# Separate scratch outputs for the router-weight match of the four early expert units on the Vector engine

A Trainium2 kernel in raw Bass, reviewed for correctness before it was run.

## The reference

~~~python
import numpy as np
import jax
import jax.numpy as jnp
def _softmax(x, axis=-1):
    return jax.nn.softmax(x, axis=axis)
def _gelu(x):
    return jax.nn.gelu(x, approximate=True)
def _silu(x):
    return jax.nn.silu(x)
def _sigmoid(x):
    return jax.nn.sigmoid(x)
def _layernorm(x, axis=-1, eps=1e-05):
    m = jnp.mean(x, axis=axis, keepdims=True)
    v = jnp.var(x, axis=axis, keepdims=True)
    return (x - m) / jnp.sqrt(v + eps)
def _scatter_add(tgt, idx, src, axis=0):
    return tgt.at[idx].add(src)
def _segment_sum(src, seg, n):
    return jax.ops.segment_sum(src, seg, n)
kernel_name = 'mk_gnn_ffn_d1_gnn_r32_8581ef'
def setup_inputs(seed: int=0):
    np.random.seed(seed)
    _w = jnp.asarray
    def _rec_inputs():
        import jax
        import jax.numpy as jnp
        _gk = jax.random.key(seed)
        x = -0.0003713 + 1 * jax.random.normal(jax.random.fold_in(_gk, 1), (3125, 256), jnp.float32)
        src = jax.random.randint(jax.random.fold_in(_gk, 2), (50000,), 0, 3125, jnp.int32)
        dst = jax.random.randint(jax.random.fold_in(_gk, 3), (50000,), 0, 3125, jnp.int32)
        _o = jnp.argsort(dst, stable=True)
        src = src[_o]
        dst = dst[_o]
        return (x, src, dst)
    x, src, dst = _rec_inputs()
    def _L0_gnn_setup():
        import jax, jax.numpy as jnp
        import numpy as np
        N = 50000
        E = 12500
        D_IN = 256
        D_HID = 256
        D_OUT = 256
        def _sage_conv(x, edge_index, W_l, W_r, b):
            src, dst = (edge_index[0], edge_index[1])
            msgs = x[src]
            agg_sum = jax.ops.segment_sum(msgs, dst, num_segments=x.shape[0])
            deg = jax.ops.segment_sum(jnp.ones((edge_index.shape[1],), x.dtype), dst, num_segments=x.shape[0])
            agg = agg_sum / jnp.maximum(deg, 1.0)[:, None]
            return agg @ W_l + x @ W_r + b
        key = jax.random.key(seed)
        ks = jax.random.split(key, 8)
        x = jax.random.normal(ks[0], (N, D_IN), dtype=jnp.float32)
        edge_index = jax.random.randint(ks[1], (2, E), 0, N, dtype=jnp.int64)
        def glorot(k, fan_in, fan_out):
            lim = float(np.sqrt(6.0 / (fan_in + fan_out)))
            return jax.random.uniform(k, (fan_in, fan_out), jnp.float32, -lim, lim)
        return {'x': x, 'edge_index': edge_index, 'W1_l': glorot(ks[2], D_IN, D_HID), 'W1_r': glorot(ks[3], D_IN, D_HID), 'b1': jnp.zeros((D_HID,), jnp.float32), 'W2_l': glorot(ks[4], D_HID, D_OUT), 'W2_r': glorot(ks[5], D_HID, D_OUT), 'b2': jnp.zeros((D_OUT,), jnp.float32)}
    _L0_gnn_all = _L0_gnn_setup()
    _L0_gnn_in = {k: v for k, v in _L0_gnn_all.items() if k in ('W1_l', 'W1_r', 'b1', 'W2_l', 'W2_r', 'b2')}
    del _L0_gnn_all
    def _L0_ffn_setup():
        import jax, jax.numpy as jnp
        import numpy as np
        NUM_EXPERTS = 8
        TOP_K = 2
        B, S, D = (8, 256, 256)
        def _moe(tokens, router_w, w1, b1, w2, b2):
            N = tokens.shape[0]
            E = router_w.shape[0]
            logits = tokens.astype(jnp.float32) @ router_w.astype(jnp.float32).T
            probs = jax.nn.softmax(logits, axis=-1)
            rw, re = jax.lax.top_k(probs, TOP_K)
            if TOP_K > 1:
                rw = rw / jnp.maximum(rw.sum(-1, keepdims=True), 1e-12)
            rw = rw.astype(tokens.dtype)
            combine = jnp.zeros((N, E), tokens.dtype).at[jnp.arange(N)[:, None], re].set(rw)
            out = tokens
            for e in range(E):
                h = jax.nn.gelu(tokens @ w1[e] + b1[e], approximate=False)
                y = h @ w2[e] + b2[e]
                out = out + combine[:, e:e + 1] * y
            return out
        key = jax.random.key(seed)
        ks = jax.random.split(key, 4)
        scale = 1.0 / np.sqrt(D).astype(np.float32)
        return {'input_embeddings': jax.random.normal(ks[0], (B, S, D), jnp.float32), 'router_w': jax.random.normal(ks[1], (NUM_EXPERTS, D), jnp.float32) * scale, 'w1': jax.random.normal(ks[2], (NUM_EXPERTS, D, D), jnp.float32) * scale, 'b1': jnp.zeros((NUM_EXPERTS, D), jnp.float32), 'w2': jax.random.normal(ks[3], (NUM_EXPERTS, D, D), jnp.float32) * scale, 'b2': jnp.zeros((NUM_EXPERTS, D), jnp.float32)}
    _L0_ffn_all = _L0_ffn_setup()
    _L0_ffn_in = {k: v for k, v in _L0_ffn_all.items() if k in ('router_w', 'w1', 'b1', 'w2', 'b2')}
    del _L0_ffn_all
    return {'x': x, 'src': src, 'dst': dst, 'L0_gnn_W1_l': _L0_gnn_in['W1_l'], 'L0_gnn_W1_r': _L0_gnn_in['W1_r'], 'L0_gnn_b1': _L0_gnn_in['b1'], 'L0_gnn_W2_l': _L0_gnn_in['W2_l'], 'L0_gnn_W2_r': _L0_gnn_in['W2_r'], 'L0_gnn_b2': _L0_gnn_in['b2'], 'L0_ffn_router_w': _L0_ffn_in['router_w'], 'L0_ffn_w1': _L0_ffn_in['w1'], 'L0_ffn_b1': _L0_ffn_in['b1'], 'L0_ffn_w2': _L0_ffn_in['w2'], 'L0_ffn_b2': _L0_ffn_in['b2']}
def reference(x, src, dst, L0_gnn_W1_l, L0_gnn_W1_r, L0_gnn_b1, L0_gnn_W2_l, L0_gnn_W2_r, L0_gnn_b2, L0_ffn_router_w, L0_ffn_w1, L0_ffn_b1, L0_ffn_w2, L0_ffn_b2):
    import jax
    import jax.numpy as jnp
    def _L0_gnn_ref(x, edge_index, W1_l, W1_r, b1, W2_l, W2_r, b2):
        import jax, jax.numpy as jnp
        import numpy as np
        N = 50000
        E = 12500
        D_IN = 256
        D_HID = 256
        D_OUT = 256
        def _sage_conv(x, edge_index, W_l, W_r, b):
            src, dst = (edge_index[0], edge_index[1])
            msgs = x[src]
            agg_sum = jax.ops.segment_sum(msgs, dst, num_segments=x.shape[0])
            deg = jax.ops.segment_sum(jnp.ones((edge_index.shape[1],), x.dtype), dst, num_segments=x.shape[0])
            agg = agg_sum / jnp.maximum(deg, 1.0)[:, None]
            return agg @ W_l + x @ W_r + b
        h = _sage_conv(x, edge_index, W1_l, W1_r, b1)
        h = jax.nn.relu(h)
        out = _sage_conv(h, edge_index, W2_l, W2_r, b2)
        return out
    def _L0_ffn_ref(input_embeddings, router_w, w1, b1, w2, b2):
        import jax, jax.numpy as jnp
        import numpy as np
        NUM_EXPERTS = 8
        TOP_K = 2
        B, S, D = (8, 256, 256)
        def _moe(tokens, router_w, w1, b1, w2, b2):
            N = tokens.shape[0]
            E = router_w.shape[0]
            logits = tokens.astype(jnp.float32) @ router_w.astype(jnp.float32).T
            probs = jax.nn.softmax(logits, axis=-1)
            rw, re = jax.lax.top_k(probs, TOP_K)
            if TOP_K > 1:
                rw = rw / jnp.maximum(rw.sum(-1, keepdims=True), 1e-12)
            rw = rw.astype(tokens.dtype)
            combine = jnp.zeros((N, E), tokens.dtype).at[jnp.arange(N)[:, None], re].set(rw)
            out = tokens
            for e in range(E):
                h = jax.nn.gelu(tokens @ w1[e] + b1[e], approximate=False)
                y = h @ w2[e] + b2[e]
                out = out + combine[:, e:e + 1] * y
            return out
        b, s, d = input_embeddings.shape
        tokens = input_embeddings.reshape(b * s, d)
        return _moe(tokens, router_w, w1, b1, w2, b2).reshape(b, s, d)
    edge_index = jnp.stack([src, dst])
    x = x + _L0_gnn_ref(_layernorm(x, axis=-1), edge_index, L0_gnn_W1_l, L0_gnn_W1_r, L0_gnn_b1, L0_gnn_W2_l, L0_gnn_W2_r, L0_gnn_b2)
    x = x + _L0_ffn_ref(_layernorm(x, axis=-1)[None], L0_ffn_router_w, L0_ffn_w1, L0_ffn_b1, L0_ffn_w2, L0_ffn_b2)[0]
    return x
_drawn_inputs = setup_inputs
def setup_inputs(seed=0):
    import zlib
    import numpy as np
    out = dict(_drawn_inputs(seed))
    spreads = {'L0_gnn_b1': (0.0, 0.1),
     'L0_gnn_b2': (0.0, 0.1),
     'L0_ffn_b1': (0.0, 0.378),
     'L0_ffn_b2': (0.0, 0.1)}
    factors = {}
    for name, (base, spread) in spreads.items():
        noise = np.random.default_rng([zlib.crc32(name.encode()), seed]).standard_normal(out[name].shape)
        drawn = base * np.exp(spread * noise) if base else spread * noise
        out[name] = jnp.asarray(drawn.astype(out[name].dtype))
    for name, factor in factors.items():
        out[name] = (out[name] * factor).astype(out[name].dtype)
    return out
~~~

## The kernel before

This version failed with a data race:

~~~text
RaceCondition: Single-core race (core 0)
WRITE(adj) without proper synchronization with prior op WRITE(adj) which is DVE instruction #980, but this WRITE is only synchronized with DVE instructions through #978.
Prior Instruction I-3458 : DVE TensorScalarPtr out=[dt.float32@adj_set+14508:[[40500, 128], [1, 2]], dt.float32@adj_set+15170:[[40500, 128], [1, 1]]] in=[dt.float32@adj_set+4538:[[40500, 128], [1, 2]], dt.float32@onehots_set+1207:[[2024, 128], [1, 1]], dt.float32@adj_set+4536:[[40500, 128], [1, 2]]] op0=AluOpType.is_equal reverse0=False op1=AluOpType.mult reverse1=False apply_transpose=False is_tensor_scalar_addr=False is_scalar_tensor_tensor=True is_tensor_tensor_scan=False negate_second_output=False 
Current Instruction I-3466 : DVE TensorScalarPtr out=[dt.float32@adj_set+14508:[[40500, 128], [1, 2]], dt.float32@adj_set+15094:[[40500, 128], [1, 1]]] in=[dt.float32@adj_set+1298:[[40500, 128], [1, 2]], dt.float32@adj_set+17685:[[40500, 128], [1, 1]], dt.float32@adj_set+1296:[[40500, 128], [1, 2]]] op0=AluOpType.is_equal reverse0=False op1=AluOpType.mult reverse1=False apply_transpose=False is_tensor_scalar_addr=False is_scalar_tensor_tensor=True is_tensor_tensor_scan=False negate_second_output=False 
~~~

Parts that the change does not touch are left out, as marked.

~~~python
from contextlib import ExitStack
import concourse.bass as bass
from concourse import mybir
F32 = mybir.dt.float32
F16 = mybir.dt.float16
I32 = mybir.dt.int32
U32 = mybir.dt.uint32
ALU = mybir.AluOpType
ACT = mybir.ActivationFunctionType
AX = mybir.AxisListType
RMAX = bass.bass_isa.ReduceOp.max
P = 128
EPS = 1e-5
EXPONENT_AT = 23
def build(nc, x, src, dst, w1l, w1r, b1, w2l, w2r, b2, router_w, ew1, eb1, ew2, eb2, out):
    N, D = x.shape
    E = src.shape[0]
    KD = D // P
    NT = -(-N // P)
    LAST = N - (NT - 1) * P
    WD = 5
    KEYS = NT * WD
    GW = 8
    HALF = 2
    OF_BANK = 4
    NW = NT * P // WD
    NGROUP = NW // GW
    WPP = P
    NG = NW // WPP
    PARTS = ((0, 3), (3, NG))
    NEED = [-(-(t + 1) * P // (GW * WD)) for t in range(NT)]
    LEAD = 2
    FIRST_GROUPS = NEED[LEAD - 1]
    X_PARTS = ((0, 2), (2, 6), (6, 12), (12, 18), (18, NT - 1), (NT - 1, NT))
    LN_PARTS = ((0, 2), (2, 6), (6, 12), (12, 18), (18, NT))
    DEG_AT = 400
    RUN = 125
    FIRSTS = 4
    CHUNK = FIRSTS * RUN
    NCH = E // CHUNK
    ALL_COLS = 400
    ALL_ROWS = E // ALL_COLS
    AC = NT * P + GW * WD
    SPARE_AT = NT * P
    NE = router_w.shape[0]
    TOPK = 2
    BATCH = 4
    FIRST_OF = (0, 4, 8, 12, 16, 20, 23)
    NB = len(FIRST_OF)
    IN_BATCH = [b - a for a, b in zip(FIRST_OF, FIRST_OF[1:] + (NT,))]
    KEPT = 2 * BATCH
    LAST_AT = (NB - 1) * BATCH + IN_BATCH[-1] - 1
    SUMS = 4
    PAIR = 2 * P
    REGION = N + PAIR + (-(N + PAIR)) % 16
    MAX_PAIRS = (TOPK * N) // PAIR + NE
    UNITS = 4
    EARLY = tuple(range(NE - UNITS, NE))
    SEEN = 16
    MIN_ROUNDS = -(-(-(-TOPK * N // PAIR) - UNITS) // UNITS)
    MAX_ROUNDS = -(-MAX_PAIRS // UNITS)
    NTAB = UNITS * MAX_ROUNDS + 4
    MID_BATCH = 3
    XW = D + 8
    COEF, CHOSEN, NODE_ID = D, D + TOPK, D + 2 * TOPK
# ... lines 66 to 68 left out
    with ExitStack() as ctx:
        def sb(name, shape, dt):
            return ctx.enter_context(nc.sbuf_tensor(name, shape, dt))
        def sem(name):
            return ctx.enter_context(nc.semaphore(name))
        bank = [ctx.enter_context(nc.psum_tensor(f"bank{i}", [P, 512], F32)) for i in range(4, 8)]
        counts_ps = ctx.enter_context(nc.psum_tensor("counts_ps", [P, 4, 512], F32))
        z1_dram = nc.dram_tensor("z1_dram", (NT * P, D), F32, kind="Internal").ap()
        z2_dram = nc.dram_tensor("z2_dram", (NT * P, D), F32, kind="Internal").ap()
        y2_dram = nc.dram_tensor("y2_dram", (NT * P, 2 * D), F16, kind="Internal").ap()
        xs_dram = nc.dram_tensor("xs_dram", (NE * REGION + PAIR + TOPK * P, XW), F32, kind="Internal").ap()
# ... lines 80 to 114 left out
        STEP = 4
        STEPS = ALL_COLS // STEP
# ... lines 117 to 135 left out
        below = early([FIRSTS, NW], F16, NCH)
        wlo_i = early([NG], I32, WPP)
        wlo_m = early([NG], F32, WPP)
        row_f = early([NG], F32, WPP)
        row_u = early([NG], U32, WPP)
        crow = early([NG, RUN], I32, WPP)
        cless = early([NG, RUN], F32, WPP)
        start_f = early([NG], F32, WPP)
        start_u = early([NG], U32, WPP)
        cnt_f = early([NG], F32, WPP)
        run_d = early([NG, RUN], I32, WPP)
        run_s = early([NG, RUN], I32, WPP)
        rel = early([NG, RUN], F32, WPP)
        valid = early([NG, RUN], F32, WPP)
        inside = early([NG, RUN], F32, WPP)
        yx = y[:, :, :].bitcast(F32)
        blk_i = early([NG, RUN], I32, WPP)
        lo_i = early([NG, RUN], I32, WPP)
        key_f = early([NG, RUN], F32, WPP)
        key1 = early([NG, RUN], F32, WPP)
        lo1 = early([NG, RUN], F32, WPP)
        not_end = early([NG], F32, WPP)
        rel_t = early([NW], F16, RUN)
        deg_eq = early([NW, WD], F16, RUN)
        b1sq = early([D], F32)
        w2_early = early([KD, D], F32)
        wsq = [early([KD, D], F32) for _ in range(3)]
        ones = early([P], F32)
        minus_half = early([NT], F32)
        bn = early([NT, 6], F32)
        mv = early([NT, 2], F32)
        veps = early([NT], F32)
        nmean = early([NT], F32)
        oh_used = [0]
        def later(shape, dt, flat=onehots, used=oh_used):
            n = 1
            for d in shape:
                n *= d
            a = flat[:, used[0]:used[0] + 2 * n].bitcast(dt)
            used[0] += 2 * n
            if len(shape) == 2:
                a = a.rearrange("p (a b) -> p a b", b=shape[1])
            if len(shape) == 3:
                a = a.rearrange("p (a b c) -> p a b c", b=shape[1], c=shape[2])
            return a
        def later_h(shape):
            n = shape[0] if len(shape) == 1 else shape[0] * shape[1]
            a = onehots[:, oh_used[0]:oh_used[0] + n]
            oh_used[0] += n + n % 2
            return a if len(shape) == 1 else a.rearrange("p (a b) -> p a b", b=shape[1])
        tok = ([w_flat[:, k * XW:(k + 1) * XW] for k in range(2 * KD - 1)] + [lo_t[:, 0:2 * XW].bitcast(F32)]
               + [later([XW], F32) for _ in range(KEPT - 2 * KD)])
        pad_t = biases[:, 0:XW]
        meta = key_t[:, 2 * NTAB:2 * NTAB + 2 * NB * BATCH * (XW - D)].bitcast(F32).rearrange("p (t c) -> p t c", c=XW - D)
        uo = yo[:, :].bitcast(F32)
        tri = later_h([P])
        ones_h = later_h([P])
        rw_t = later([KD, NE], F32)
        iota_e = later([NE], F32)
        iota_ei = later([NE], I32)
        lg = later([BATCH, NE], F32)
        mx = later([BATCH, NE], F32)
        mix = later([BATCH, NE], U32)
        less = later([BATCH, NE], F32)
        ex = later([BATCH, NE], F32)
        pick = later([BATCH, TOPK], F32)
        mask = later([BATCH * TOPK, NE], F32)
        both = later_h([BATCH, NE])
        pairs_of = later_h([BATCH, NE])
        before = later_h([BATCH + 1, NE])
        esum = later([BATCH], F32)
        resum = later([BATCH], F32)
        prob = later([BATCH, TOPK], F32)
        base_e = later([NE], F32)
        pos = later([BATCH, NE], F32)
        posm = later([BATCH * TOPK, NE], F32)
        slot_f = later([BATCH * TOPK], F32)
        slots = later([NB * BATCH * TOPK], U32)
        node = later([NB * BATCH], F32)
        spare = later([TOPK], F32)
        mid_f = later([2, NE], F32)
        mid_i = later([2, NE], I32)
        mid = later([2, NE], F32)
        b1_t = later([KD, NE], F32)
        end_i = later([NE], I32)
        start_e = later([NE], F32)
        skip_e = later([NE], F32)
        full = later([UNITS + 1], F32)
        need_i = later([2], I32)
        assert oh_used[0] <= 2 * GW * (P + KEYS)
        FREE_TILES = 2 * KD * D // P
        ew2_sb, eb2_sb = (adj[:, n * NE:(n + 1) * NE, 0:2 * KD * D].bitcast(F32) for n in range(2))
        ew1_sb = adj[:, 2 * NE:3 * NE, 0:2 * KD * D].bitcast(F32)
        assert 3 * NE <= NT and KD == 2
        def ew(of, e, k):
            return of[:, bass.ds(e, 1), k * D:(k + 1) * D].rearrange("p a n -> p (a n)")
        moe_used = [2 * KD * D]
        def expert(shape, dt):
            n = 2
            for d in shape:
                n *= d
            if moe_used[0] % AC == 0:
                moe_used[0] += 2 * KD * D
            if moe_used[0] // AC != (moe_used[0] + n - 1) // AC:
                moe_used[0] = (moe_used[0] // AC + 1) * AC + 2 * KD * D
            assert moe_used[0] % AC + n <= AC
            return later(shape, dt, adj_flat, moe_used)
        def halves(a):
            return a.rearrange("p (h n) -> p h n", h=2)
        xe = [halves(expert([2 * XW], F32)) for _ in range(2)]
        xe_early = [halves(expert([2 * XW], F32)) for _ in EARLY]
        w1_of = [expert([KD, D], F32) for _ in range(2)]
        xe_t = [expert([KD * PAIR], F32) for _ in range(2)]
        ge_t = [expert([KD * PAIR], F32) for _ in range(2)]
        ysum = [halves(expert([2 * D], F32)) for _ in range(2)]
        ye = [halves(expert([2 * D], F32)) for _ in range(UNITS)]
        xt_ps = [counts_ps[:, s, :] for s in range(2)]
        hid_ps = [counts_ps[:, 2 + s, :] for s in range(2)]
        y_ps = [halves(bank[2 + s][:, :]) for s in range(2)]
        ids = [expert([2], U32) for _ in range(UNITS)]
        match = [[expert([TOPK], F32) for _ in range(2)] for _ in range(2)]
        tab_c = expert([2 * (NTAB + UNITS)], F32)
        tab_id = expert([2 * (NTAB + UNITS)], F32)
        cnt = expert([NE], F32)
        nt_i = expert([NE], I32)
        cum = [expert([NE], F32) for _ in range(4)]
        iota_j = key_t[:, 0:2 * NTAB].bitcast(I32)
        jf = expert([NTAB], F32)
        bound = expert([2 * NE], F32)
        weight = expert([2 * NE], F32)
        skip = expert([NE], F32)
        past = expert([2 * NE, NTAB], F32)
        landed = expert([2 * NE, NTAB], F32)
        skipped = expert([NE, NTAB], F32)
        tab_e = expert([NTAB], F32)
        tab_w = expert([NTAB], F32)
        tab_row = expert([NTAB], F32)
        tab_ef = expert([NTAB], F32)
        tab_ei = expert([NTAB], I32)
        tab_wi = expert([NTAB], I32)
        tab_ri = expert([NTAB], I32)
        nround_i = expert([2], I32)
        names = ["edges_in", "x_in", "w_in", "consts", "iota", "first_ge", "firsts", "chunk_ix", "start_ix",
                 "keys", "keys_tr", "onehot", "counted", "adj_in", "wsq", "wnorm", "wsum", "wroot", "scaled",
                 "var_in", "rstd_in", "normed", "nrm_tr", "nrm_t_in", "projected", "hi_in", "yz_in",
                 "agg", "z_in", "h_in", "y2_out", "zx_taken", "sums_free", "logits_in", "tok_free", "pad_ok",
                 "flag_in", "flag_all", "tri_in", "rw_in", "u_ready", "u_out", "logits", "top", "expd",
                 "masks", "prefix", "slots", "flag_out", "all_in", "all_free", "all_keys", "all_onehot",
                 "all_counted", "y_free", "z2_last", "all_window", "all_kept", "all_done", "deg_eq", "deg_counted", "all_degrees",
                 "held", "pool_held", "pool_step", "z1_in", "table", "ends", "padded", "zeros", "meta_in",
                 "ew_in", "b1_in", "xe_tr", "xe_t_in", "hid", "ge_in", "ye_ps", "ye_in",
                 "ysum_in", "rdeg_in", "w1_in", "filled", "need_in"]
        S = {n: sem(n) for n in names}
        for n in ("next_in", "wl_in", "wr_in", "w2_in", "b_in", "var1_in", "rstd1_in", "rel_in"):
            S[n] = sem(n)
        x1_in = [sem(f"x1_in{c}") for c in range(len(X_PARTS))]
        z_out = [sem(f"z_out{q}") for q in range(2)]
        DIRECT = 2
        CHUNKS = ((0, 5), (5, 10), (10, 15), (15, 20), (20, NT - DIRECT))
        NQ = len(CHUNKS)
        y2_in = [sem(f"y2_in{c}") for c in range(NQ)]
        chain = sem("dve_chain")
        chunk_in = [sem(f"chunk_in{q}") for q in range(2)]
        run_in = [sem(f"run_in{q}") for q in range(2)]
        scattered = [sem(f"scattered{q}") for q in range(2)]
        xe_in = [sem(f"xe_in{s}") for s in range(2)]
        ye_out = [sem(f"ye_out{u}") for u in range(UNITS)]
        early_in = [sem(f"early_in{u}") for u in range(UNITS)]
        block = ctx.enter_context(nc.Block(no_gpsimd_drain=True))
        runs_src = src[0:E].rearrange("(p c) -> p c", c=RUN)
        runs_dst = dst[0:E].rearrange("(p c) -> p c", c=RUN)
        chunks = dst.rearrange("(p c) -> p c", c=CHUNK)
        runs_of_dst = dst.rearrange("(p c) -> p c", c=RUN)
        nrm_of = (nrm[:, :], xt[:, :])
        nrm_t_of = (nrm_t[:, :], zi[:, :])
        z_of = (zt[:, :], yo[:, :].bitcast(F32))
        out_of = (bank[1], bank[3])
        turned_of = (bank[0], bank[2])
        sizes = [(hi - lo) * WPP for lo, hi in PARTS]
        key_at = (counts_ps[0:RUN, 0, 0:sizes[0]], counts_ps[0:RUN, 3, 0:sizes[1]])
        lo_at = (counts_ps[0:RUN, 1, 0:sizes[0]], counts_ps[0:RUN, 3, sizes[1]:2 * sizes[1]])
        rel_at = (counts_ps[0:RUN, 2, 0:sizes[0]], counts_ps[0:RUN, 2, 0:sizes[1]])
        def tile_rows(ap, t):
            return ap[bass.ds(t * P, P), :]
        def all_z1(engine):
            for q in range(2):
                engine.wait_ge(z_out[q], 16 * len(range(q, NT, 2)))
        def groups_of(t):
            return range(NEED[t + LEAD - 1], NEED[t + LEAD]) if t + LEAD < NT else range(0)
        def pad_experts(engine, of):
            engine.wait_ge(S["ends"], 1)
            engine.wait_ge(S["zeros"], 1)
            for e in of:
                end = engine.value_load(end_i[0:1, e:e + 1], min_val=e * REGION, max_val=e * REGION + N)
                engine.dma_start(xs_dram[bass.ds(end, PAIR), :].rearrange("(h p) n -> p h n", p=P),
                                 pad_t.rearrange("p (h n) -> p h n", h=1).to_broadcast((P, 2, XW))
                                 ).then_inc(S["padded"], 16)
        @block.sync
        def _(sp):
            def x_part(c):
                lo, hi = X_PARTS[c]
                sp.dma_start(yx[:, lo:hi, :], x[lo * P:hi * P, :].rearrange("(t p) n -> p t n", p=P)
                             ).then_inc(x1_in[c], 16)
            def weights(to, of, done):
                sp.dma_start(to, of.rearrange("(k p) n -> p k n", p=P)).then_inc(S[done], 16)
            x_part(0)
            sp.dma_start(dchunk, chunks).then_inc(S["edges_in"], 16)
            weights(w[:, :, 0:D], w1l, "wl_in")
            weights(w[:, :, D:2 * D], w1r, "wr_in")
            x_part(1)
            sp.dma_start(dnext[0:NCH - 1, 0:1], chunks[1:NCH, 0:1]).then_inc(S["next_in"], 16)
            weights(w2_early, w2l, "w2_in")
            for b, v in ((b1b, b1), (b2b, b2)):
                sp.dma_start(b[:, :], v.rearrange("(a n) -> a n", a=1).to_broadcast((P, D))).then_inc(S["b_in"], 16)
            for c in range(2, len(X_PARTS) - 1):
                x_part(c)
            sp.wait_ge(S["pad_ok"], 1)
            sp.dma_start(yx[0:LAST, NT - 1, :], x[(NT - 1) * P:N, :]).then_inc(x1_in[-1], 16)
            for t in range(NT):
                sp.wait_ge(S["z1_in"], t + 1)
                sp.dma_start(z1_dram[t * P:(t + 1) * P, :], z_of[t % 2]).then_inc(z_out[t % 2], 16)
# ... lines 357 to 416 left out
            for q in range(2):
# ... lines 418 to 420 left out
                sp.sem_inc(S["held"], 1)
            for u, e in enumerate(EARLY):
                sp.dma_start(xe_early[u], xs_dram[e * REGION:e * REGION + PAIR, :].rearrange("(h p) n -> p h n", p=P)
                             ).then_inc(early_in[u], 16)
# ... lines 425 to 457 left out
        def _(pool):
# ... lines 459 to 503 left out
            g.affine_select(out=spare, in_=spare, compare_op=ALU.is_ge, fill=0.0, base=-LAST,
                            pattern=[[0, TOPK]], channel_multiplier=1).then_inc(S["iota"], 1)
            g.iota(meta[:, :, NODE_ID - D:NODE_ID - D + 1], [[P, NB * BATCH], [0, 1]], base=0, channel_multiplier=1,
                   allow_small_or_imprecise_dtypes=True).then_inc(S["iota"], 1)
            g.affine_select(out=tri, in_=tri, compare_op=ALU.is_gt, fill=0.0, base=0,
# ... lines 509 to 595 left out
        def _(dve):
# ... lines 597 to 856 left out
            dve.wait_ge(S["iota"], 11)
            v.memset(pad_t[:, CHOSEN:NODE_ID], -1.0)
            v.tensor_scalar(pad_t[:, NODE_ID:NODE_ID + 1], meta[:, 0:1, NODE_ID - D:NODE_ID - D + 1]
                            .rearrange("p t c -> p (t c)"), float(NT * P), None, ALU.add).then_inc(S["zeros"], 1)
            link(v.tensor_copy(iota_e, iota_ei))
            link(v.tensor_scalar(base_e, iota_e, float(REGION), None, ALU.mult))
            link(v.tensor_scalar(start_e, iota_e, float(EARLY[0]), float(PAIR), ALU.is_ge, ALU.mult))
            link(v.tensor_tensor(start_e, start_e, base_e, ALU.add))
            link(v.tensor_scalar(skip_e, iota_e, float(EARLY[0] - 1), REGION / PAIR, ALU.is_equal, ALU.add))
            link(v.tensor_scalar(rdeg[:, :], rdeg[:, :], i2, None, ALU.mult))
            dve.sem_inc(S["sums_free"], 1)
# ... lines 868 to 899 left out
            def choose(j):
# ... lines 901 to 913 left out
                link(v.tensor_copy(pick, mix[:, :, 0:TOPK]))
                v.tensor_copy(meta[:, FIRST_OF[j]:FIRST_OF[j] + BATCH, CHOSEN - D:NODE_ID - D], pick)
                link(v.tensor_tensor(mask, iota_e.rearrange("p (a e) -> p a e", a=1).to_broadcast((P, BATCH * TOPK, NE)),
                                     each(pick.rearrange("p t k -> p (t k)"), NE), ALU.is_equal))
                by_rank = mask.rearrange("p (t k) e -> p t k e", k=TOPK)
# ... lines 919 to 931 left out
                link(v.reciprocal(resum, esum))
                v.tensor_tensor(meta[:, FIRST_OF[j]:FIRST_OF[j] + BATCH, COEF - D:CHOSEN - D], prob, each(resum, TOPK), ALU.mult)
            def place(j):
                dve.wait_ge(S["prefix"], j + 1)
                link(v.tensor_tensor(pos, bank[3][:, 0:BATCH * NE].rearrange("p (t e) -> p t e", e=NE),
                                     base_e.rearrange("p (a e) -> p a e", a=1).to_broadcast((P, BATCH, NE)), ALU.add))
                last = v.tensor_tensor(base_e, base_e, bank[3][:, BATCH * NE:(BATCH + 1) * NE], ALU.add)
                if j == NB - 1:
                    link(last)
                    v.tensor_copy(end_i, base_e).then_inc(S["ends"], 1)
                for k in range(TOPK):
                    last = v.tensor_tensor(posm.rearrange("p (t k) e -> p t k e", k=TOPK)[:, :, k, :],
                                           mask.rearrange("p (t k) e -> p t k e", k=TOPK)[:, :, k, :], pos, ALU.mult)
                link(last)
                for q in range(IN_BATCH[j]):
                    t = FIRST_OF[j] + q
                    v.tensor_copy(tok[t % KEPT][:, D:XW], meta[:, t:t + 1, :].rearrange("p t c -> p (t c)"))
                link(v.tensor_reduce(slot_f, posm, AX.X, ALU.add))
                if j == NB - 1:
                    at = (IN_BATCH[j] - 1) * TOPK
                    link(v.scalar_tensor_tensor(slot_f[:, at:at + TOPK], slot_f[:, at:at + TOPK], node[:, LAST_AT:LAST_AT + 1],
                                                spare, ALU.mult, ALU.add))
                v.tensor_copy(slots[:, FIRST_OF[j] * TOPK:(FIRST_OF[j] + BATCH) * TOPK], slot_f).then_inc(S["slots"], 1)
            for t in range(NT):
                x2_and_var(t)
                j = t // BATCH
                if t % BATCH == 2 and 0 < j < NB - 1:
                    place(j - 1)
                if t == NT - 1:
                    place(NB - 2)
                norm_and_sum(t)
                if t % BATCH == 0 and 0 < j < NB - 1:
                    choose(j - 1)
                if t % BATCH == 2 and 0 < j < NB - 1:
                    if j == MID_BATCH:
                        link(v.tensor_tensor(mid_f[:, 0, :], base_e, start_e, ALU.subtract))
                        v.tensor_scalar(mid_i[:, 0, :], mid_f[:, 0, :], 0.0, None, ALU.max)
                        link(v.tensor_scalar(mid_i[:, 1, :], mid_f[:, 0, :], 0.0, float(PAIR - 1), ALU.max, ALU.add))
                        link(v.tensor_scalar(mid_i, mid_i, PAIR.bit_length() - 1, None, ALU.logical_shift_right))
                        v.tensor_copy(mid, mid_i)
                if t == SEEN + 2:
                    link(v.tensor_tensor(full[:, 0:UNITS], base_e[:, EARLY[0]:], start_e[:, EARLY[0]:], ALU.is_ge))
                    link(v.tensor_reduce(full[:, UNITS:], full[:, 0:UNITS], AX.X, ALU.min))
                    for q in range(2):
                        whole = 16 * TOPK * len(range(q, NT, 2))
                        last = v.tensor_scalar(need_i[:, q:q + 1], full[:, UNITS:], float(16 * TOPK * SEEN // 2 - whole),
                                               float(whole), ALU.mult, ALU.add)
                    last.then_inc(S["need_in"], 1)
                if t == FIRST_OF[NB - 1]:
                    choose(NB - 2)
            choose(NB - 1)
            place(NB - 1)
            dve.wait_ge(S["agg"], 2 * NT)
            link(v.tensor_tensor(cnt, base_e, start_e, ALU.subtract))
            link(v.tensor_scalar(nt_i, cnt, 0.0, float(PAIR - 1), ALU.max, ALU.add))
            link(v.tensor_scalar(nt_i, nt_i, PAIR.bit_length() - 1, None, ALU.logical_shift_right))
            v.tensor_copy(jf, iota_j)
            link(v.tensor_copy(cum[0], nt_i))
            for n, d in enumerate((1, 2, 4)):
                v.tensor_copy(cum[n + 1][:, 0:d], cum[n][:, 0:d])
                link(v.tensor_tensor(cum[n + 1][:, d:NE], cum[n][:, d:NE], cum[n][:, 0:NE - d], ALU.add))
            total = cum[3][:, NE - 1:NE]
            v.tensor_copy(bound[:, 0:NE], cum[3])
            v.tensor_copy(bound[:, 2 * NE - 1:], total)
            v.tensor_tensor(bound[:, NE:2 * NE - 1], cum[3][:, 0:NE - 1], mid[:, 0, 1:NE], ALU.add)
            v.tensor_copy(weight[:, 0:NE], mid[:, 1, :])
            v.tensor_tensor(weight[:, NE:], cum[0], mid[:, 1, :], ALU.subtract)
            v.scalar_tensor_tensor(skip, cum[0], -1.0, skip_e, ALU.mult, ALU.add)
            link(v.tensor_scalar(nround_i[:, 1:2], total, float(UNITS - 1), None, ALU.add))
            def over(a, n):
                return a.rearrange("p (e a) -> p e a", a=1).to_broadcast((P, n, NTAB))
            link(v.tensor_tensor(past, jf.rearrange("p (a j) -> p a j", a=1).to_broadcast((P, 2 * NE, NTAB)),
                                 over(bound, 2 * NE), ALU.is_ge))
            v.tensor_reduce(tab_e, past[:, 0:NE, :].rearrange("p e j -> p j e"), AX.X, ALU.add)
            link(v.tensor_tensor(skipped, past[:, 0:NE, :], over(skip, NE), ALU.mult))
            v.tensor_reduce(tab_row, skipped.rearrange("p e j -> p j e"), AX.X, ALU.add)
            link(v.tensor_tensor(landed, past, over(weight, 2 * NE), ALU.mult))
            v.tensor_scalar(tab_ef, tab_e, float(NE - 1), None, ALU.min)
            link(v.tensor_reduce(tab_w, landed.rearrange("p e j -> p j e"), AX.X, ALU.add))
            link(v.tensor_tensor(tab_row, tab_row, jf, ALU.add))
            v.tensor_scalar(tab_ri, tab_row, float(PAIR), float(NE * REGION), ALU.mult, ALU.min)
            v.tensor_copy(tab_ei, tab_ef)
            v.tensor_copy(tab_wi, tab_w)
            v.tensor_scalar(nround_i[:, 0:1], nround_i[:, 1:2], UNITS.bit_length() - 1, None, ALU.logical_shift_right).then_inc(S["table"], 1)
            dve.wait_ge(S["ew_in"], 16 * 3 * NE)
            dve.wait_ge(S["table"], 1)
            rounds = dve.value_load(nround_i[0:1, 0:1], min_val=MIN_ROUNDS, max_val=MAX_ROUNDS)
            def keep_meta(i, s, arrived):
                dve.wait_ge(xe_in[s], arrived)
                v.tensor_copy(halves(tab_id[:, bass.ds(i * 2, 2)]), xe[s][:, :, NODE_ID:NODE_ID + 1])
                for h in range(2):
                    last = v.scalar_tensor_tensor(match[s][h], xe[s][:, h, CHOSEN:NODE_ID], tab_ef[:, bass.ds(i, 1)],
                                                  xe[s][:, h, COEF:CHOSEN], ALU.is_equal, ALU.mult,
                                                  accum_out=tab_c[:, bass.ds(i * 2 + h, 1)])
                last.then_inc(S["meta_in"], 1)
            def result(i, n, u):
                s = u % 2
                e = dve.value_load(tab_ei[0:1, bass.ds(i, 1)], min_val=0, max_val=NE - 1)
                dve.wait_ge(S["meta_in"], n * UNITS + (UNITS + u + 1))
                dve.wait_ge(ye_out[u], n * 32 + 64)
                dve.sem_inc(S["held"], 1)
                v.tensor_copy(ids[u], tab_id[:, bass.ds(i * 2, 2)])
                dve.wait_ge(S["ye_in"], n * (2 * UNITS) + (2 * UNITS + 2 * u + 2))
                dve.wait_ge(S["ye_ps"], n * UNITS + (UNITS + u + 1))
                v.tensor_tensor(ysum[s], y_ps[s], ew(eb2_sb, e, 0).rearrange("p (h n) -> p h n", h=1)
                                .to_broadcast((P, 2, D)), ALU.add).then_inc(S["ysum_in"], 1)
            def keep_w1(i, s):
                e = dve.value_load(tab_ei[0:1, bass.ds(i, 1)], min_val=0, max_val=NE - 1)
                v.tensor_copy(w1_of[s].rearrange("p k n -> p (k n)"),
                              ew1_sb[:, bass.ds(e, 1), :].rearrange("p a n -> p (a n)")).then_inc(S["w1_in"], 1)
            def early_result(u):
                e, at, rows_in = EARLY[u], 2 * (NTAB + u), xe_early[u]
                dve.wait_ge(early_in[u], 16)
                v.tensor_copy(ids[u], rows_in[:, :, NODE_ID:NODE_ID + 1].rearrange("p h a -> p (h a)"))
                for h in range(2):
                    last = v.scalar_tensor_tensor(match[u % 2][h], rows_in[:, h, CHOSEN:NODE_ID], iota_e[:, e:e + 1],
                                                  rows_in[:, h, COEF:CHOSEN], ALU.is_equal, ALU.mult,
                                                  accum_out=tab_c[:, at + h:at + h + 1])
                last.then_inc(S["meta_in"], 1)
                dve.wait_ge(S["meta_in"], u + 1)
                dve.wait_ge(S["ye_in"], 2 * u + 2)
                dve.wait_ge(S["ye_ps"], u + 1)
                v.tensor_tensor(ysum[u % 2], y_ps[u % 2], ew(eb2_sb, e, 0).rearrange("p (h n) -> p h n", h=1)
                                .to_broadcast((P, 2, D)), ALU.add).then_inc(S["ysum_in"], 1)
            early_result(0)
            early_result(1)
            keep_w1(0, 0)
            keep_w1(1, 1)
            early_result(2)
            keep_meta(0, 0, 16)
            early_result(3)
            keep_meta(1, 1, 16)
            dve.wait_ge(S["hid"], UNITS + 1)
            keep_w1(2, 0)
            keep_meta(2, 0, 32)
            with dve.Fori(0, rounds) as n:
                for u in range(UNITS):
                    result(n * UNITS + u, n, u)
                    keep_w1(n * UNITS + (u + 3), 1 - u % 2)
                    keep_meta(n * UNITS + (u + 3), 1 - u % 2, n * 32 + 16 * ((u + 3) // 2 + 1))
        @block.tensor
        def _(pe):
            te = nc.tensor
            pe.wait_ge(S["consts"], 2)
            def norms(q):
                for k in range(KD):
                    last = te.matmul(counts_ps[:, q, 0:D], ones, wsq[q][:, k, :], start=(k == 0), stop=(k == KD - 1))
                return last
            def turn(t):
                pe.wait_ge(S["normed"], t + 1)
                if t >= 2:
                    pe.wait_ge(S["nrm_t_in"], t - 1)
                for k in range(KD):
                    last = te.transpose(turned_of[t % 2][:, k * P:(k + 1) * P],
                                        nrm_of[t % 2][:, k * P:(k + 1) * P], ident[:, :])
                last.then_inc(S["nrm_tr"], 1)
            def project_x(t):
                pe.wait_ge(S["nrm_t_in"], t + 1)
                if t >= 2:
                    pe.wait_ge(S["yz_in"], t - 1)
                    pe.wait_ge(S["z1_in"], t - 1)
                for k in range(KD):
                    last = te.matmul(out_of[t % 2][:, :], nrm_t_of[t % 2][:, k * P:(k + 1) * P], w[:, k, :],
                                     start=(k == 0), stop=(k == KD - 1))
                last.then_inc(S["projected"], 1)
            def turn_keys(part):
                lo, hi = PARTS[part]
                pe.wait_ge(S["keys"], part + 1)
                if part == 1:
                    pe.wait_ge(S["rel_in"], 1)
                for to, a in ((rel_at[part], rel), (key_at[part], key1), (lo_at[part], lo1)):
                    for k in range(lo, hi):
                        last = te.transpose(to[:, (k - lo) * WPP:(k - lo + 1) * WPP], a[:, k, :], ident[:, :])
                last.then_inc(S["keys_tr"], 1)
            def first_chunks():
                pe.wait_ge(S["first_ge"], 1)
                for k in range(NG):
                    for j in range(FIRSTS):
                        last = te.matmul(counts_ps[0:WPP, 3, k:k + 1], below[:, j, k * WPP:(k + 1) * WPP],
                                         one_h[0:NCH, :], start=(j == 0), stop=(j == FIRSTS - 1))
                last.then_inc(S["firsts"], 1)
            def degrees():
                pe.wait_ge(S["deg_eq"], 1)
                pe.wait_ge(S["nrm_t_in"], 20)
                deg_flat = deg_eq.rearrange("p w d -> p (w d)")
                for t in range(NT):
                    last = te.matmul(bank[2][:, DEG_AT + t:DEG_AT + t + 1], deg_flat[:, t * P:(t + 1) * P], one_h[0:RUN, :],
                                     start=True, stop=True)
                last.then_inc(S["deg_counted"], 1)
            def counts(group):
                if group >= 2:
                    pe.wait_ge(S["adj_in"], group - 1)
                else:
                    pe.wait_ge(S["rel_in"], 2)
                group_counts(pe, group, group % 2)
            pe.wait_ge(S["iota"], 4)
            turn(0)
            pe.wait_ge(S["wsq"], 1)
            norms(0).then_inc(S["wnorm"], 1)
            turn(1)
            pe.wait_ge(S["wl_in"], 16)
            pe.wait_ge(S["wr_in"], 16)
            for t in range(NT):
                project_x(t)
                if t == 18:
                    degrees()
                if t == 0:
                    first_chunks()
                if t == 1:
                    turn(2)
                if 0 < t < NT - 2:
                    turn(t + 2)
                if t == 1:
                    pe.wait_ge(S["wsq"], 3)
                    norms(1)
                    norms(2).then_inc(S["wnorm"], 1)
                if t == 11:
                    turn_keys(0)
                if t == 13:
                    turn_keys(1)
                if t >= 18:
                    counts(t - 18)
            def transposes(t):
                for k in range(KD):
                    last = te.transpose(bank[0][:, k * P:(k + 1) * P], nrm[:, k * P:(k + 1) * P], ident[:, :])
                last.then_inc(S["nrm_tr"], 1)
# ... lines 1158 to 1313 left out
            def early_hidden(u):
                e, s = EARLY[u], u % 2
                pe.wait_ge(S["xe_t_in"], u + 1)
                if u >= 2:
# ... lines 1318 to 1324 left out
            def early_product(u):
                e, s = EARLY[u], u % 2
                pe.wait_ge(S["ge_in"], u + 1)
                if u >= 2:
# ... lines 1329 to 1365 left out
        def _(act):
# ... lines 1367 to 1486 left out
            act.wait_ge(S["zeros"], 1)
            for e in EARLY:
                act.dma_start(xs_dram[e * REGION:e * REGION + PAIR, :].rearrange("(h p) n -> p h n", p=P),
                              pad_t.rearrange("p (h n) -> p h n", h=1).to_broadcast((P, 2, XW))
# ... lines 1491 to 1502 left out
            def early_gelu(u):
# ... lines 1504 to 1507 left out
                for m in range(KD):
                    last = a.activation(ge_t[s][:, m * PAIR:(m + 1) * PAIR], hid_ps[s][:, m * PAIR:(m + 1) * PAIR], ACT.Gelu,
                                        bias=b1_t[:, m, EARLY[u]:EARLY[u] + 1])
                last.then_inc(S["ge_in"], 1)
            def early_weigh(u):
# ... lines 1513 to 1561 left out
_INS = ["x", "src", "dst", "L0_gnn_W1_l", "L0_gnn_W1_r", "L0_gnn_b1", "L0_gnn_W2_l", "L0_gnn_W2_r", "L0_gnn_b2",
        "L0_ffn_router_w", "L0_ffn_w1", "L0_ffn_b1", "L0_ffn_w2", "L0_ffn_b2"]
def kernel(**inputs):
# ... lines 1565 to 1570 left out
    for name in _INS:
        a = _np.ascontiguousarray(inputs[name])
        arrays[f"in_{name}"] = a
        args.append(nc.dram_tensor(f"in_{name}", a.shape, _mybir.dt.from_np(a.dtype), kind="ExternalInput").ap())
    out = nc.dram_tensor("out_0", arrays["in_x"].shape, F32, kind="ExternalOutput").ap()
# ... lines 1576 to 1580 left out
~~~

## The change

The Vector engine picks each row's routing coefficient with a `scalar_tensor_tensor` whose elementwise output is scratch and whose accumulator goes to `tab_c`. The early units and the looped units shared the scratch pairs `match[s][h]`, and the detector reported two unordered writes there. The change gives each early unit its own pair, `match_early[u][h]`, carved from the reused adjacency buffer. `match` is then left to `keep_meta` alone.

~~~diff
--- before.py
+++ after.py
@@ -242,8 +242,9 @@
             return later(shape, dt, adj_flat, moe_used)
         def halves(a):
             return a.rearrange("p (h n) -> p h n", h=2)
         xe = [halves(expert([2 * XW], F32)) for _ in range(2)]
+        match_early = [[expert([TOPK], F32) for _ in range(2)] for _ in EARLY]
         xe_early = [halves(expert([2 * XW], F32)) for _ in EARLY]
         w1_of = [expert([KD, D], F32) for _ in range(2)]
         xe_t = [expert([KD * PAIR], F32) for _ in range(2)]
         ge_t = [expert([KD * PAIR], F32) for _ in range(2)]
@@ -1043,9 +1044,9 @@
                 e, at, rows_in = EARLY[u], 2 * (NTAB + u), xe_early[u]
                 dve.wait_ge(early_in[u], 16)
                 v.tensor_copy(ids[u], rows_in[:, :, NODE_ID:NODE_ID + 1].rearrange("p h a -> p (h a)"))
                 for h in range(2):
-                    last = v.scalar_tensor_tensor(match[u % 2][h], rows_in[:, h, CHOSEN:NODE_ID], iota_e[:, e:e + 1],
+                    last = v.scalar_tensor_tensor(match_early[u][h], rows_in[:, h, CHOSEN:NODE_ID], iota_e[:, e:e + 1],
                                                   rows_in[:, h, COEF:CHOSEN], ALU.is_equal, ALU.mult,
                                                   accum_out=tab_c[:, at + h:at + h + 1])
                 last.then_inc(S["meta_in"], 1)
                 dve.wait_ge(S["meta_in"], u + 1)
~~~

## The check

The check is the build for the chip, then a run in the instruction-level simulator with its race detector on. The run must end, and the outputs must be finite and agree with the reference within bounds. The ways it can end:

A. it passes
B. a data race: two accesses to the same memory (SBUF, PSUM or DRAM) that nothing orders, a PSUM bank conflict among them
C. a semaphore race: a wait that different increments can meet, or an increment or clear that is not ordered with a wait and can change what the wait sees
D. deadlock or hang: instructions wait on each other for ever, whether the build finds the cycle, the simulator stops, or the run times out
E. NaN or inf turns up in an output or on the way
F. wrong values: finite, but they differ from the reference by more than the check allows
G. a read of memory that was never written or still holds another tile's data, or an access out of bounds
H. the build refuses the kernel: no space, an operand or instruction that the hardware rules do not allow, or a check of the builder such as low-precision accumulation
I. the chip stops the program with an error

## The review, before the run

**What the reported race was.** Offsets are in fp32 words and `AC` is 1620 words.
- `xe[1]` starts at 1040, so its COEF column is 1296. The current instruction is therefore `keep_meta(1, 1, 16)`, and its accumulator at 15094 is `tab_c`+2, with `tab_c` at 15092.
- The prior accumulator, 15170, is `tab_c`+78. With NTAB = 36 that is `early_result(3)`, h = 0. Both write `match[1][0]` at 14508.
- The `meta_in` increments come in the order early 0, 1, 2 (values 1 to 3), `keep_meta(0)` (4), `early_result(3)` (5), `keep_meta(1)` (6), `keep_meta(2)` (7).
- So `dve.wait_ge(S["meta_in"], u + 1)` with u = 3 is met by `keep_meta(0)`. That is #978, exactly the bound in the message; #980 is not covered.

**Does the change remove it?** Yes. `match_early[u][h]` has eight distinct pairs, each written once and read by nobody. The premature wait remains, but the scratch it failed to protect is no longer shared.

**Other things that wait might protect for u = 3.**
- `ids[3]` and `tab_c[78:80]` are written before the `ysum` add on the same in-order engine. A consumer that waits for that add's `ysum_in` sees them. The ACT consumer `early_weigh` is hidden, but it needs `ysum` and so should wait on `ysum_in`.
- `ids[u]` is rewritten in the loop only after `dve.wait_ge(ye_out[u], n * 32 + 64)`.

**`match` inside `keep_meta`.**
- `keep_meta(2, 0)` rewrites `match[0]` after `keep_meta(0)`. The wait for 4 in `early_result(3)` orders exactly that pair.
- `keep_meta(3, 1)` rewrites `match[1]` after `keep_meta(1)`, value 6. `result(0)` waits only for 5, so the order must come through `xe_in[1]` reaching 32. The refill of `xe[1]` must itself wait until `keep_meta(1)` has read the buffer. That issuer is in omitted lines, but the refill needs this wait anyway to protect `xe[1]`.
- `result(i)` waits for 5, 6, 7 for i = 0, 1, 2. The matching `tab_id` copies are covered at 4, 6, 7, so the interleaved early increment does no harm here.

The Trainium skill, "VectorE: DVE Perf Modes", says back-to-back Vector instructions are not a visibility fence.

**Allocation.**
- `xe` fills words 512 to 1568 of adjacency row 0. The eight pairs take 1568 to 1584, below 1620, so the assert holds.
- `xe_early[0]` already moved to row 1 (2132), because 528 words did not fit after 1568, and it still does. `xe_early[3]`'s COEF stays at 4536, and `match`, `tab_c` and `tab_ef` keep their addresses. Nothing else moves.
- The expert weights occupy only the first 512 words of each row, so there is no overlap.

**Reuse of the new bytes.** They are fp16 columns 3136 to 3168 of adjacency tile 0, padding destinations in groups 78 and 79. `NEED[24]` is 80, so the last aggregation should require both groups. `dve.wait_ge(S["agg"], 2 * NT)` precedes the first `early_result`. Spare columns start at 3200, clear of these.

**Shapes and numerics.** Output `[P, 2]` fp32 matches both inputs, and the accumulator target and formula are unchanged. The table arithmetic starts early experts one pair later through `skip_e`. The loop's largest index is 34, inside NTAB = 36.

**Counts later on.** `hid` at `UNITS + 1`, `ye_in` plus `2 * UNITS`, `ye_ps` plus `UNITS` and `ye_out` plus 32 look like one consistent shift for four early units. The earlier run had already passed `early_result(3)` and `xe_in[1] >= 16` on this engine, so early loads, padding and partial scatter waits were exercised.

**Least trust.** The first trips of `dve.Fori(0, rounds)`, which the previous run never reached. There the hidden refill waits on `meta_in` and the accumulating output writes must agree with the early units' extra counts. A forgotten offset would be another race or a hang.

Chances: A 67%, B 16%, C 2%, D 5%, E 1%, F 5%, G 2%, H 1%, I 1%.

Forecast: A

## The result

The version passed the check.

## Why

**The shared scratch was the reported race.** Both instructions write `adj_set+14508`.
- The later one reads words 1296 and 1298. `xe[1]` starts at word 1040, so these are COEF and CHOSEN of its first half, and the instruction is `keep_meta(1, 1, 16)`, h = 0.
- The earlier one reads 4536 and 4538. `xe_early[3]` starts at 4280, so it is `early_result(3)`, h = 0.
- Before the change both used `match[1][0]` as their elementwise output.

**Why the wait between them did not help.** In code order `meta_in` rises on these calls: `early_result(0)` to 1, `early_result(1)` to 2, `early_result(2)` to 3, `keep_meta(0)` to 4, `early_result(3)` to 5.
- For u = 3, `dve.wait_ge(S["meta_in"], u + 1)` asks for 4, which `keep_meta(0)` already gives.
- The message agrees. If the last instruction of `keep_meta(0)` is #978, the `ids` copy is #979 and the h = 0 match is #980.
- For u = 0, 1 and 2 the same wait names the unit's own increment. Only unit 3 was exposed.

**What holds now.** `match_early[u][h]` is written once per pair, and the diff contains its only uses, all as outputs. The wait is still one short for unit 3, but no later write meets that scratch. The failing run and the passing run differ only in this scratch, so they decide the point. Waiting for 5 in unit 3 would have covered #980 and #981 as well (not run).

**What still rewrites `match`.** Only `keep_meta` does.
- `keep_meta(2, 0)` follows `keep_meta(0, 0)`. The wait for 4 in `early_result(3)` orders this pair.
- From `keep_meta(3, 1)` on, the preceding `result(j - 3)` waits for `meta_in` at j + 2, while `keep_meta(j - 2)`, for j of 3 or more, raises it to j + 3. That wait is one short in every trip.
- The likeliest visible edge that can close this is `dve.wait_ge(xe_in[s], arrived)`, provided the refill of `xe[s]` waits until `keep_meta(j - 2)` has read it. A refill issued earlier would race on `xe[s]`, and the `match` rewrite would lose this edge (not run).

**The data the loop takes.** For i of 1 or more, `keep_meta(i)` raises `meta_in` to i + 5, and `result(i)` waits for i + 5 before it copies `tab_id`. For i = 0 the wait for 5 exceeds the 4 that is needed. Dropping unit 3's increment without changing these counts would make `result(i)` wait for the increment of `keep_meta(i + 1)` (not run).

**Addresses.** `xe` ends at word 1568 of a 1620-word row, and the eight new pairs take 16 words. `xe_early[0]` needs 528 words, so it went to word 2132 before and still does, and every later buffer keeps its place. The looped accumulators reach at most index 69 of `tab_c`. The early ones use 72 to 79.

**Reuse of the adjacency bytes.** `dve.wait_ge(S["agg"], 2 * NT)` precedes the first early unit, as it precedes the Vector engine's writes to the other expert buffers.

**What is not settled.** The refill code and the `early_weigh` code are left out, so the exact edges there are not visible. The pass shows that the detector found them sufficient. `MIN_ROUNDS` is 6, so the loop ran at least 24 units, but the actual number of rounds is not printed.

## On a chip

No chip run is shown, so timing, table accuracy and the real order of accesses there stay open. The Trainium skill's page "VectorE: DVE Perf Modes" reports stale reads between consecutive Vector instructions with no semaphore, so correctness on a chip rests on the semaphore edges, some of them in left-out lines, being complete. Whether the old overlap on never-read scratch would have changed any output on a chip is not shown.

## The review in hindsight

The forecast was right. The deciding step was decoding both instructions from their addresses and then listing the `meta_in` increments in code order. This showed that unit 3's wait was met by `keep_meta(0)`, and that the shared scratch was the only thing in the printed code that the missing edge failed to protect. Recomputing the allocation then showed that nothing else moved.

One step was narrower than it should have been. The review says "`keep_meta(3, 1)` rewrites `match[1]` after `keep_meta(1)`, value 6" and treats the need for the `xe_in` edge at that call. The same arithmetic holds for every later call: `keep_meta(j)` follows a wait for j + 2, while the previous user of its scratch raises `meta_in` to j + 3. The dependence on the refill therefore recurs in each trip. It is the most important edge not visible in the code, and the pass indicates that it holds.

The review also placed least trust in the first trips of the loop, which the failing run had not reached. That was a fair use of the evidence.

## What to carry to other kernels

When two producers raise one counting semaphore, write out the increments in code order and check which one meets each wait. An interleaved increment can satisfy a wait meant for a later instruction. Outputs that nobody reads still count as writes to the race detector, so scratch shared across such producers needs its own slot or an edge that orders the writes. After adding a buffer to a packed region, recompute the following addresses and the wait that frees the bytes.
